# A change to a kernel

A Trainium2 kernel in Tile. Each change is traced through the code before it is run; then its result is given, and at the end why.

## The inputs

From the reference program:

~~~python
kernel_name = 'mk_adj_preln_d4_adj_64_76e23d'
~~~

The reference program's inputs, by name, type and shape:

~~~text
x: float32 [16, 1024, 64]
adj: float32 [16, 1024, 1024]
nodemask: bool [16, 1024]
L0_gnn_t: float32 []
L0_gnn_W1: float32 [128, 64]
L0_gnn_b1: float32 [64]
L0_gnn_W2: float32 [64, 64]
L0_gnn_b2: float32 [64]
L0_gnn_E1: float32 [128, 64]
L0_gnn_be1: float32 [64]
L0_gnn_E2: float32 [64, 1]
L0_gnn_be2: float32 [1]
L2_gnn_W1: float32 [64, 128]
L2_gnn_b1: float32 [128]
L2_gnn_W2: float32 [128, 64]
L2_gnn_b2: float32 [64]
L3_gnn_W_neighbors: float32 [64, 64]
L3_gnn_W_self: float32 [64, 64]
L3_gnn_bias: float32 [1, 64]
~~~

## The kernel

This version passes the check below. Parts that the changes do not touch are left out, as marked.

~~~python
from contextlib import ExitStack
import concourse.bass as bass
import concourse.tile as tile
from concourse import mybir
from concourse._compat import with_exitstack
F32 = mybir.dt.float32
F16 = mybir.dt.float16
BF = mybir.dt.bfloat16
I32 = mybir.dt.int32
U16 = mybir.dt.uint16
U8 = mybir.dt.uint8
AF = mybir.ActivationFunctionType
ALU = mybir.AluOpType
AX = mybir.AxisListType
P = 128
C = 64
NB = 8
N = 1024
G = 32
L = 32
NCG = 16
NK = 6
NP = 4
T_THRESH = 10.0
F_ID, F_SW, F_ROW, F_LIDX, F_SGN, F_S2, F_RK, F_END = 0, 128, 380, 385, 386, 387, 403, 915
B_SW, B_SW2, B_LB, B_END = 0, 252, 504, 3576
H_ID, H_OFF, H_ONE, H_G, H_PI, H_END = 0, 128, 256, 384, 516, 1028
I16 = mybir.dt.int16
GROUPS = [
# ... lines 30 to 35 left out
BIG = 1e30
E_ID, E_ONE, E_CAP, E_LOW, E_CN, E_HALF, E_Q, E_END = 0, 128, 256, 264, 272, 280, 288, 352
J_ID, J_BIG, J_OFF, J_ST, J_ROW, J_ONE, J_PI, J_NI, J_NEG, J_END = 0, 128, 256, 384, 896, 1920, 2048, 2176, 2184, 2312
PLACES = [21, 19, 17, 16, 15, 13, 12, 11]
PACKS, NPACK = [(0, 0, 21, 2, 64), (1, 0, 23, 1, 32), (1, 32, 24, 4, 24), (2, 0, 28, 10, 12)], 3
LISTS = [40, 24, 24, 16, 16, 16, 16, 16]
FIRST = [0, 40, 64, 112, 144, 176]
KB = 4
def _wanted(cap, low):
    places = set()
    for m in range(low, cap + 1):
        above = (cap + 1) // 2 - (m + 1) // 2
        places |= {above + k * (m - 1) // 4 for k in (1, 2, 3)} | {above - k * (1 - m) // 4 for k in (1, 2, 3)}
    return sorted(places)
def _network(cap, low, above):
    n = 1
    while n < cap:
# ... lines 53 to 64 left out
    live, kept = set(_wanted(cap, low)), []
# ... lines 66 to 73 left out
def _patterns(items):
# ... lines 75 to 93 left out
    return out
def _program(cap, low, above, homes):
    home, out = [0] * cap, []
    for layer, flips in zip(_network(cap, low, above), homes.split(), strict=True):
        pairs = sorted({(home[i], home[j]) for i, j, _, _ in layer})
        steps, moved = ([], []), []
        for (s, u), flip in zip(pairs, flips, strict=True):
            some = [c for c in layer if (home[c[0]], home[c[1]]) == (s, u)]
            for greater in (True, False):
                moves = flip in ("bi" if greater else "bj")
                to = (s if greater else u) ^ moves
                for first, dims in _patterns([(i, j) for i, j, a, b in some if (a if greater else b)]):
                    steps[0 if moves else 1].append((greater, s, u, to, first, dims))
                moved += [c[0 if greater else 1] for c in some if moves]
        for e in moved:
            home[e] ^= 1
        out += steps[0] + steps[1]
    return out, [(home[q], q, e) for e, q in enumerate(_wanted(cap, low))]
QT = sum(len(_wanted(cap, low)) * n for _, n, cap, low, *_ in GROUPS)
@with_exitstack
def general_path(ctx: ExitStack, tc: tile.TileContext, t: dict, out: bass.AP):
    nc = tc.nc
    x_in, adj, nodemask = t["x"], t["adj"], t["nodemask"]
    B = x_in.shape[0]
    const = ctx.enter_context(tc.tile_pool(name="const", bufs=1))
    loads = ctx.enter_context(tc.tile_pool(name="loads", bufs=3))
    graph = ctx.enter_context(tc.tile_pool(name="graph", bufs=1))
    nodes = ctx.enter_context(tc.tile_pool(name="nodes", bufs=2))
    srt = ctx.enter_context(tc.tile_pool(name="srt", bufs=2))
    wpool = ctx.enter_context(tc.tile_pool(name="wpool", bufs=2))
    work = ctx.enter_context(tc.tile_pool(name="work", bufs=2))
    rows = ctx.enter_context(tc.tile_pool(name="rows", bufs=1))
    psum = ctx.enter_context(tc.tile_pool(name="psum", bufs=1, space=bass.MemoryType.PSUM))
    dram = ctx.enter_context(tc.tile_pool(name="dram", bufs=2, space=bass.MemoryType.DRAM))
    def bank(dt=F32):
        return psum.tile([P, 2048 // mybir.dt.size(dt)], dt, tag="t", name="pt", bufs=2)
    def big(shape, dt):
        return work.tile(shape, dt, tag="big", name="big", bufs=4)
    def mid(shape, dt):
        return work.tile(shape, dt, tag="mid", name="mid", bufs=4)
    cf = const.tile([P, F_END], F32, name="cf")
    nc.sync.dma_start(cf, t["cf"])
    cb = const.tile([P, B_END], BF, name="cb")
    nc.scalar.dma_start(cb, t["cb"])
    ch = const.tile([P, H_END], F16, name="ch")
    nc.scalar.dma_start(ch, t["ch"])
    identf, identh = cf[:, F_ID:F_ID + P], ch[:, H_ID:H_ID + P]
# ... lines 141 to 147 left out
    def swin(table, o):
        return table[:, 124 - o:252 - o]
    sw_f, sw_b, sw_b256 = cf[:, F_SW:F_SW + 252], cb[:, B_SW:B_SW + 252], cb[:, B_SW2:B_SW2 + 252]
    eps = const.tile([P, 1], F32, name="eps")
    nc.vector.memset(eps, 1e-5)
    def weight(name, n):
        w = const.tile([n, t[name].shape[1]], F32, name=name)
        nc.gpsimd.dma_start(w, t[name])
        return w
    def column(name, n):
        w = const.tile([n, 1], F32, name=name)
        nc.gpsimd.dma_start(w, t[name].rearrange("(n o) -> n o", o=1))
        return w
    def along(name, src):
        w = const.tile([P, C], F32, name=name)
        nc.gpsimd.dma_start(w, bass.AP(tensor=src.tensor, offset=src.offset, ap=[[0, P], [1, C]]))
        return w[:, None, :].to_broadcast([P, NB, C])
    w01, w02 = weight("L0_gnn_W1", 2 * C), weight("L0_gnn_W2", C)
    b01, b02 = column("L0_gnn_b1", C), along("b02", t["L0_gnn_b2"])
    w21, w22 = weight("L2_gnn_W1", C), weight("L2_gnn_W2", P)
    b21, b22 = column("L2_gnn_b1", P), along("b22", t["L2_gnn_b2"])
    w3n, w3s = weight("L3_gnn_W_neighbors", C), weight("L3_gnn_W_self", C)
    b3 = along("b3", t["L3_gnn_bias"])
    mask8 = const.tile([B * NB, P], U8, name="mask8")
    nc.gpsimd.dma_start(mask8, nodemask.rearrange("b (i p) -> (b i) p", p=P))
    maskf = const.tile([B * NB, P], F32, name="maskf")
# ... lines 174 to 176 left out
    mask = const.tile([P, B, NB], F32, name="mask")
    nc.vector.tensor_copy(mask.rearrange("p b i -> p (b i)"), pm[:, :B * NB])
    def preln(x):
        ha = nodes.tile([P, NB, C + 1], F32, name="ha")
        s = nodes.tile([P, 4, NB], F32, name="stat")
# ... lines 182 to 194 left out
    def transposed(h, dst):
        for q in range(2):
            p = bank()
            for u in range(4):
                nc.tensor.transpose(p[:C, u * P:(u + 1) * P], h[:, 4 * q + u, :C], identf)
            nc.scalar.copy(dst[:, q * 512:(q + 1) * 512], p[:C, :])
    def messages(h, adjt, dst, p0):
        for q in range(2):
            p = bank()
            for j in range(NB):
                nc.tensor.matmul(p[p0:p0 + C, :], h[:, j, :C], adjt[:, j, q * 512:(q + 1) * 512],
                                 start=j == 0, stop=j == NB - 1)
            nc.scalar.copy(dst[:, q * 512:(q + 1) * 512], p[p0:p0 + C, :])
    def per_node(p, lhs, w):
        for i in range(NB):
            nc.tensor.matmul(p[:, i * C:(i + 1) * C], lhs[:, i * P:(i + 1) * P], w, start=True, stop=True)
        return p.rearrange("p (i c) -> p i c", c=C)
    def load_graph(b):
        adjt = graph.tile([P, NB, N], F32, name="adjt")
        validt = graph.tile([P, NB, N], F16, name="validt")
        rems = [work.tile([P, NB // 2, N], U8, tag="cd", name="rem") for _ in range(2)]
        for i in range(NB):
            a = loads.tile([P, N], F32, name="a")
# ... lines 218 to 232 left out
            si = nodes.tile([P, 2], I32, name="si")
            nc.vector.tensor_scalar(si[:, 0:1], cum[:, N - 1:N], 1.0, None, op0=ALU.add)
            nc.vector.tensor_scalar(si[:, 1:2], si[:, 0:1], 1, None, op0=ALU.arith_shift_right)
            sf = nodes.tile([P, 4], F32, name="sf")
# ... lines 237 to 255 left out
        deg = graph.tile([P, 3, NB], F32, name="deg")
# ... lines 257 to 264 left out
        ha = preln(x)
# ... lines 266 to 276 left out
    def layer1(x, adjt):
        ha = preln(x)
        den = nodes.tile([P, NB], F32, name="den")
# ... lines 280 to 299 left out
    def network(key, pay):
        def exchange(a, b, lo, hi, pa, pb, plo, phi, shape):
# ... lines 302 to 306 left out
            m = srt.tile([P, 512], F16, name="sm", bufs=1)
            d = srt.tile([P, 512], F16, name="sd", bufs=1)
# ... lines 309 to 317 left out
        def fresh():
            return (srt.tile([P, 512], F32, name="sk"),
                    None if pay is None else srt.tile([P, 512], F16, name="sp"))
        def step(size, mirror):
            nonlocal key, pay
            h = size // 2
            k2, p2 = fresh()
            def halves(v):
                if v is None:
                    return None, None
                v = v.rearrange("p (u v) -> p u v", v=size)
                return v[:, :, :h], (v[:, :, size - 1:h - 1:-1] if mirror else v[:, :, h:])
            (a, b), (lo, hi), (pa, pb), (plo, phi) = map(halves, (key, k2, pay, p2))
            exchange(a, b, lo, hi, pa, pb, plo, phi, (512 // size, h))
            key, pay = k2, p2
# ... lines 333 to 357 left out
    def rank_nodes(ha):
        key = srt.tile([P, 512], F32, name="sk")
# ... lines 360 to 374 left out
        scratch = dram.tile([G, C, L], F32, name="scratch")
# ... lines 376 to 378 left out
        split = srt.tile([P, 3, NCG, L], BF, name="split", bufs=1)
# ... lines 380 to 383 left out
        key = srt.tile([P, 512], F32, name="sk")
# ... lines 385 to 399 left out
        buk = srt.tile([P, NB, NCG, 4], F16, name="buk", bufs=1)
        bits = srt.tile([P, NP, NB, NCG, 4], F16, name="bits", bufs=1)
# ... lines 402 to 412 left out
    def positions(validt):
        kb = rows.tile([P, NK, N], F16, name="kb")
        kr = rows.tile([P, 512], F16, name="kr")
        coef = rows.tile([P, 512], F32, name="coef")
# ... lines 417 to 436 left out
    def bucket_weights(cg, buk, bits):
        bk = buk[:, :, cg, None, :]
        oh = wpool.tile([P, NB, G + 1, 4], BF, name="oh")
        nc.vector.tensor_tensor(oh, bk.to_broadcast([P, NB, G + 1, 4]),
                                iota_g[:, None].to_broadcast([P, NB, G + 1, 4]), ALU.is_equal)
        below = wpool.tile([P, NB, G, 4], BF, name="below")
        nc.vector.tensor_tensor(below, bk.to_broadcast([P, NB, G, 4]),
                                iota_g[:, None, 1:].to_broadcast([P, NB, G, 4]), ALU.is_lt)
        edge = wpool.tile([P, NB, G, 4], BF, name="edge", bufs=1)
        nc.vector.tensor_tensor(edge, oh[:, :, 1:], oh[:, :, :G], ALU.subtract)
        pieces = [wpool.tile([P, NB, G, 4], BF, name="piece", bufs=5) for _ in range(NP)]
# ... lines 448 to 452 left out
    def ts(o, a, s0, op0, s1=None, op1=None):
        if op1 is None:
            nc.vector.tensor_scalar(o, a, s0, None, op0=op0)
        else:
            nc.vector.tensor_scalar(o, a, s0, s1, op0=op0, op1=op1)
    SHR, AND = ALU.logical_shift_right, ALU.bitwise_and
    def bit_counts(w):
        c1, c2, c4, u = (rows.tile([P, 512], U16, name=n) for n in ("c1", "c2", "c4", "tmp"))
        tt = nc.vector.tensor_tensor
        ts(u, w, 1, SHR, 0x5555, AND)
        tt(c1, w, u, ALU.subtract)
        ts(u, c1, 2, SHR, 0x3333, AND)
        ts(c2, c1, 0x3333, AND)
        tt(c2, c2, u, ALU.add)
        ts(u, c2, 4, SHR)
        tt(c4, c2, u, ALU.add)
        ts(c4, c4, 0x0F0F, AND)
        return c1, c2, c4, u
    def select_bit(w0, w1, r):
        tt = nc.vector.tensor_tensor
        m, s, v = (rows.tile([P, 512], U16, name=n) for n in ("m", "s", "v"))
        def descend(n, first=False):
            tt(m, r, v, ALU.is_ge)
            tt(v, v, m, ALU.mult)
            tt(r, r, v, ALU.subtract)
            if first:
                ts(s, m, float(n), ALU.mult)
            else:
                ts(v, m, float(n), ALU.mult)
                tt(s, s, v, ALU.add)
# ... lines 483 to 489 left out
        top = rows.tile([P, 512], U16, name="top")
# ... lines 491 to 499 left out
        place = rows.tile([P, 512], BF, name="place", bufs=2)
        tt(place, s, top, ALU.add)
        return place
    def quantiles(ha, validt, split, buk, bits, kb, kr, coef):
        res = nodes.tile([P, NB, C], F32, name="res", bufs=1)
        for cgp in range(NCG // 2):
            acc = [psum.tile([P, 512], F32, name=n) for n in ("cu", "h0", "h1")]
            below_k = []
            for tl in range(4):
# ... lines 509 to 511 left out
                cd = work.tile([P, 2 + NP, 512], F16, name="cd")
                for i, w in enumerate(weights):
                    p = psum.tile([P, 512], F32, name="pg", bufs=2)
# ... lines 515 to 522 left out
                for k in range(NK):
                    pr = work.tile([P, 1 + NP, 512], BF, name="pr")
# ... lines 525 to 532 left out
            w0, w1, r = (rows.tile([P, 512], U16, name=n) for n in ("w0", "w1", "r"))
# ... lines 534 to 537 left out
            val = psum.tile([P, 512], F32, name="val")
            for tl in range(4):
                g, h = divmod(tl, 2)
                cg = 2 * cgp + g
                if h == 0:
                    tab = work.tile([P, 3, L, 4], BF, name="tab")
# ... lines 544 to 567 left out
            def part(v, h):
                v = v[:, 4 * h:4 * h + 4, :C].rearrange("p f (c g) -> p f g c", g=NCG)
                return v[:, :, 2 * cgp:2 * cgp + 2, :]
# ... lines 571 to 574 left out
        ha = preln(x)
        split, buk, bits = rank_nodes(ha)
        res = quantiles(ha, validt, split, buk, bits, *positions(validt))
        rt = big([P, N], F32)
        transposed(res, rt[:C])
        h1 = big([P, N], F32)
# ... lines 581 to 590 left out
        ha = preln(x)
# ... lines 592 to 602 left out
    for b in range(B):
        x = nodes.tile([P, NB, C], F32, name="x")
        nc.gpsimd.dma_start(x, x_in[b].rearrange("(i p) c -> p i c", p=P))
        adjt, validt, inv_deg = load_graph(b)
        layer0(x, adjt)
        layer1(x, adjt)
        layer2(b, x, validt)
        layer3(x, adjt, inv_deg)
        nc.gpsimd.dma_start(out[b].rearrange("(i p) c -> p i c", p=P), x)
@with_exitstack
def direct_path(ctx: ExitStack, tc: tile.TileContext, t: dict, out: bass.AP, flag):
    nc = tc.nc
    x_in, adj, nodemask = t["x"], t["adj"], t["nodemask"]
    B = x_in.shape[0]
    const = ctx.enter_context(tc.tile_pool(name="const", bufs=1))
    loads = ctx.enter_context(tc.tile_pool(name="loads", bufs=2))
    graph = ctx.enter_context(tc.tile_pool(name="graph", bufs=1))
    nodes = ctx.enter_context(tc.tile_pool(name="nodes", bufs=2))
    lists = ctx.enter_context(tc.tile_pool(name="lists", bufs=2))
    work = ctx.enter_context(tc.tile_pool(name="work", bufs=2))
    raws = ctx.enter_context(tc.tile_pool(name="raws", bufs=1))
    psum = ctx.enter_context(tc.tile_pool(name="psum", bufs=1, space=bass.MemoryType.PSUM))
    dram = ctx.enter_context(tc.tile_pool(name="dram", bufs=2, space=bass.MemoryType.DRAM))
    tt, ts, act = nc.vector.tensor_tensor, nc.vector.tensor_scalar, nc.scalar.activation
    cf = const.tile([P, E_END], F32, name="ef")
    nc.sync.dma_start(cf, t["ef"])
    ch = const.tile([P, J_END], F16, name="eh")
    nc.scalar.dma_start(ch, t["eh"])
    identf, onesf = cf[:, E_ID:E_ID + P], cf[:, E_ONE:E_ONE + P]
    cap8, low8, cn8, half8 = (cf[:, e:e + NB] for e in (E_CAP, E_LOW, E_CN, E_HALF))
    identh, big_i, offdiag, minus_i = (ch[:, e:e + P] for e in (J_ID, J_BIG, J_OFF, J_NEG))
    stair, pidx = ch[:, J_ST:J_ST + N // 2], ch[:, J_PI:J_PI + P]
    nid = ch[:, J_NI:J_NI + NB]
    jrow, onerow = ch[0:1, J_ROW:J_ROW + N], ch[0:1, J_ONE:J_ONE + P]
    cols = const.tile([P, 8], F32, name="cols")
    eps, none, wcol = cols[:, :1], cols[:, 1:3], cols[:, 3:6]
    nc.vector.memset(eps, 1e-5)
    bad = const.tile([P, NB], F32, name="bad")
    nc.vector.memset(bad, 0.0)
    over_all = const.tile([P, NB], F32, name="over_all")
    nc.vector.memset(over_all, 0.0)
    def weight(name, n):
        w = const.tile([n, t[name].shape[1]], F32, name=name)
        nc.gpsimd.dma_start(w, t[name])
        return w
    def column(name, n, twice=1):
        w = const.tile([twice * n, 1], F32, name=name)
        for u in range(twice):
            nc.gpsimd.dma_start(w[u * n:(u + 1) * n], t[name].rearrange("(n o) -> n o", o=1))
        return w
    def both_halves(name, apart=0):
        w = const.tile([P, t[name].shape[1] + apart], F32, name=name)
        if apart:
            nc.vector.memset(w, 0.0)
        for u in range(2):
            nc.gpsimd.dma_start(w[u * C:(u + 1) * C, u * apart:u * apart + t[name].shape[1]], t[name])
        return w
    def row(name, src):
        w = const.tile([1, C], F32, name=name)
        nc.gpsimd.dma_start(w, bass.AP(tensor=src.tensor, offset=src.offset, ap=[[C, 1], [1, C]]))
        return w[:, None, :].to_broadcast([1, NB, C])
    w01, w02 = weight("L0_gnn_W1", 2 * C), both_halves("L0_gnn_W2", C)
    b01, b02 = column("L0_gnn_b1", C, 2), row("b02", t["L0_gnn_b2"])
    w21, w22 = both_halves("L2_gnn_W1"), weight("L2_gnn_W2", P)
    b21, b22 = column("L2_gnn_b1", P), row("b22", t["L2_gnn_b2"])
    w3n, w3s = both_halves("L3_gnn_W_neighbors", C), both_halves("L3_gnn_W_self", C)
    b3 = row("b3", t["L3_gnn_bias"])
    mask8 = lists.tile([B * NB, P], U8, tag="nbt", name="mask8")
    nc.gpsimd.dma_start(mask8, nodemask.rearrange("b (i p) -> (b i) p", p=P))
    maskf = lists.tile([B * NB, P], F32, tag="ab", name="maskf")
    nc.vector.tensor_copy(maskf, mask8)
    pm = psum.tile([P, 512], F32, tag="t", name="pt", bufs=3)
    nc.tensor.transpose(pm[:, :B * NB], maskf, identf[:B * NB, :B * NB])
    mask = const.tile([P, B, NB], F32, name="mask")
    nc.vector.tensor_copy(mask.rearrange("p b i -> p (b i)"), pm[:, :B * NB])
    class Clock:
        dve = pe = act = pool = 0.0
    clk = Clock()
    def after(dve=0.0, pe=0.0, act=0.0, lat=0.3):
        clk.dve += dve
        at = clk.dve
        if pe:
            clk.pe = at = max(clk.pe, at) + pe
        if act:
            clk.act = at = max(clk.act, at) + act
        return at + lat
    def bank(dt=F32):
        return psum.tile([P, 2048 // mybir.dt.size(dt)], dt, tag="t", name="pt", bufs=3)
    def bank2():
        return psum.tile([P, N], F32, tag="t2", name="pt2", bufs=2)
    def big(u, shape):
        return work.tile(shape, F32, tag=f"big{u}", name="big", bufs=1)
    def mid(u, shape):
        return work.tile(shape, F32, tag=f"mid{u}", name="mid", bufs=2)
    def preln(u, x, ha):
        s = nodes.tile([P, 4, NB], F32, name="stat")
        xc = mid(u, [P, NB, C])
        sq = mid(u, [P, NB, C])
        nc.vector.tensor_reduce(s[:, 0], x, AX.X, ALU.add)
        ts(s[:, 1], s[:, 0], 1.0 / C, None, op0=ALU.mult)
        tt(xc, x, s[:, 1, :, None].to_broadcast([P, NB, C]), ALU.subtract)
        act(sq, xc, AF.Square)
        yield after(1.5, act=0.65, lat=1.2)
        nc.vector.tensor_reduce(s[:, 2], sq, AX.X, ALU.add)
        act(s[:, 3], s[:, 2], AF.Sqrt, bias=eps, scale=1.0 / C)
        yield after(0.7, act=1.0, lat=1.5)
        nc.vector.reciprocal(s[:, 2], s[:, 3])
        tt(xc, xc, s[:, 2, :, None].to_broadcast([P, NB, C]), ALU.mult)
        act(ha[:, :, :C], xc, AF.Relu)
        yield after(0.9, act=0.65)
    def transposed(h, dst):
        for q in range(2):
            p = bank()
            for u in range(4):
                nc.tensor.transpose(p[:C, u * P:(u + 1) * P], h[:, 4 * q + u, :C], identf)
            nc.scalar.copy(dst[:, q * 512:(q + 1) * 512], p[:C, :])
        clk.pe = max(clk.pe, clk.dve) + 3
        clk.act = max(clk.act, clk.pe) + 1.2
    def messages(h, adjt, dst, p0, n=C):
        p = bank2()
        for j in range(NB):
            for q in range(2):
                s = slice(q * 512, (q + 1) * 512)
                nc.tensor.matmul(p[p0:p0 + n, s], h[:, j, :n], adjt[:, j, s], start=j == 0, stop=j == NB - 1)
        nc.scalar.copy(dst, p[p0:p0 + n, :])
    def paired(hs, dst):
        p = bank()
        for q in range(4):
            for e, h in enumerate(hs):
                nc.tensor.matmul(p[:, q * P:(q + 1) * P], h[:, 2 * q:2 * q + 2, :].rearrange("p u c -> p (u c)"), identf,
                                 start=e == 0, stop=e == len(hs) - 1)
        nc.scalar.copy(dst, p)
        clk.pe = max(clk.pe, clk.dve) + 2.0 * len(hs)
        clk.act = max(clk.act, clk.pe) + 0.7
    def per_node(p, lhs, w, n, bias=None, x=None):
        o = NB // n * C
        v = p.rearrange("p (i c) -> p i c", c=C)
        if bias is not None:
            nc.tensor.matmul(v, onesf[:1], bias, start=True, stop=False)
        if x is not None:
            nc.tensor.matmul(v, identf, x, start=False, stop=False)
        for i in range(n):
            nc.tensor.matmul(p[:, i * o:(i + 1) * o], lhs[:, i * P:(i + 1) * P], w, start=bias is None,
                             stop=bias is None or i == n - 1)
        return v
    def even(v, u):
        return v.rearrange("c (q u p) -> c u q p", u=2, p=P)[:, u]
    marks = []
    slots = const.tile([1, 8], F32, name="mark")
    opened = const.tile([1, 2], F32, name="gate")
    def gate():
        if not marks or clk.dve > marks[-1] + 3.0:
            k = len(marks)
            nc.vector.memset(slots[:, k % 8:k % 8 + 1], 0.0)
            clk.dve += 0.15
            nc.gpsimd.tensor_copy(opened[:, k % 2:k % 2 + 1], slots[:, k % 8:k % 8 + 1])
            marks.append(clk.dve)
    state = [dict() for _ in range(B)]
    done = set()
    queued = []
    def load_rows(k):
        if k < B * NB // 2:
            a = loads.tile([P, 2, N], F32, name="a", bufs=2)
            nc.sync.dma_start(a, adj[k // 4, k % 4 * 2 * P:(k % 4 + 1) * 2 * P, :].rearrange("(u p) n -> p u n", p=P))
            queued.extend((a[:, 0], a[:, 1]))
    def adjacency(b):
        g = state[b]
        adjt = graph.tile([P, NB, N], F32, name="adjt")
        nb = graph.tile([P, NB, N], F16, name="nb")
        mn = nodes.tile([P, 3, NB], F32, name="mn")
# ... lines 773 to 790 left out
        g.update(adjt=adjt, at=clk.act)
        done.add(("rows", b))
        si = nodes.tile([P, 2, NB], I32, name="si")
        sf = nodes.tile([P, 4, NB], F32, name="sf")
# ... lines 795 to 804 left out
        gone = graph.tile([P, NB, N], F16, name="gone")
        signs = nodes.tile([P, NB], F32, name="signs", bufs=1)
        def flipped(i):
            nbt = lists.tile([P, NB, P], F16, name="nbt")
            act(nbt, adjt[:, :, i * P:(i + 1) * P], AF.Sign, accum_out=signs[:, i:i + 1])
            return nbt
        nbt = flipped(0)
        waiting = None
        for i in range(NB):
# ... lines 814 to 821 left out
            for q in range(2):
                s = slice(q * 512, (q + 1) * 512)
                act(gone[:, i, s], p[:, s], AF.Abs, bias=sf[:, 2 + q, i:i + 1], scale=2.0)
            nbt = following
            ready = after(0, pe=3.7, act=2.4, lat=3.0)
            if waiting:
                yield waiting[1]
                ts(gone[:, waiting[0], :], gone[:, waiting[0], :], sf[:, 1, waiting[0]:waiting[0] + 1], -1.0,
                   op0=ALU.is_equal, op1=ALU.mult)
                clk.dve += 0.5
            waiting = (i, ready)
        yield waiting[1]
        ts(gone[:, waiting[0], :], gone[:, waiting[0], :], sf[:, 1, waiting[0]:waiting[0] + 1], -1.0,
           op0=ALU.is_equal, op1=ALU.mult)
        clk.dve += 0.5
        tt(signs, signs, mn[:, 2], ALU.subtract)
        tt(over_all, over_all, signs, ALU.add)
        keys_d = dram.tile([N, N], F16, name="keys_d")
        ms = nodes.tile([P, NB], F32, name="ms")
        for i in range(NB):
            p = bank2()
            for q in range(2):
                s = slice(q * 512, (q + 1) * 512)
                nc.tensor.matmul(p[:, s], big_i, nb[:, i, s], start=True, stop=False)
                nc.tensor.matmul(p[:, s], big_i, gone[:, i, s], start=False, stop=False)
                nc.tensor.matmul(p[:, s], onerow, jrow[:, s], start=False, stop=False)
                for j in range(4 * q, 4 * q + 4):
                    d = slice(j * P, (j + 1) * P)
                    nc.tensor.matmul(p[:, d], gone[:, j, i * P:(i + 1) * P], big_i, start=False,
                                     stop=j == 4 * q + 3 and i // 4 != q)
                if i // 4 == q:
                    nc.tensor.matmul(p[:, i * P:(i + 1) * P], identh, big_i, start=False, stop=True)
            if b:
                act(nb[:, i, :], p, AF.Relu)
            else:
                ts(nb[:, i, :], p, 0.0, None, op0=ALU.max)
            if i % 2:
                nc.sync.dma_start(keys_d[(i - 1) * P:(i + 1) * P].rearrange("(u p) n -> p u n", p=P), nb[:, i - 1:i + 1])
            act(p, p, AF.Sign, accum_out=ms[:, i:i + 1])
            yield after(0, pe=4.5, act=2.3) - 4.0
        mv = nodes.tile([P, NB], F32, name="mv", bufs=1)
        act(mv, ms, AF.Copy, bias=512.0, scale=0.5)
        yield clk.act + 2.0
        key = nodes.tile([P, NB], F32, name="key", bufs=1)
        nc.vector.scalar_tensor_tensor(key, ms, 512.0, cn8, op0=ALU.mult, op1=ALU.add)
        neg = nodes.tile([P, NB], F32, name="neg", bufs=1)
        ts(neg, key, -1.0, None, op0=ALU.mult)
        p = bank2()
        for q in range(2):
            spread = lists.tile([P, 4, P], F32, tag="ab", name="spread")
            tt(spread, identf[:, None, :].to_broadcast([P, 4, P]),
               key[:, 4 * q:4 * q + 4, None].to_broadcast([P, 4, P]), ALU.mult)
            nc.tensor.matmul(p[:, q * 512:(q + 1) * 512], onesf, spread.rearrange("p j m -> p (j m)"),
                             start=True, stop=True)
        over = nodes.tile([P, NB], F32, name="over", bufs=1)
        for i in range(NB):
            sink = lists.tile([P, N], F16, tag="ab", name="sink")
            act(sink, p, AF.Sign, bias=neg[:, i:i + 1], accum_out=over[:, i:i + 1])
        yield after(1.6, pe=1.3, act=10.5, lat=2.0)
        pos = nodes.tile([P, NB], I32, name="pos", bufs=5)
        ts(pos, over, 0.5, 511.5, op0=ALU.mult, op1=ALU.add)
        pi = nodes.tile([P, 2, NB], I32, name="pi", bufs=1)
        ts(pi[:, 0], pos, P - 1, None, op0=ALU.bitwise_and)
        ts(pi[:, 1], pos, 7, None, op0=ALU.arith_shift_right)
        ph = nodes.tile([P, 2, NB], F16, name="ph", bufs=1)
        nc.vector.tensor_copy(ph, pi)
        low = lists.tile([P, NB, P], F16, tag="ab", name="low")
        tt(low, pidx[:, None, :].to_broadcast([P, NB, P]), ph[:, 0, :, None].to_broadcast([P, NB, P]), ALU.is_equal)
        high = nodes.tile([P, NB, NB], F16, name="high", bufs=1)
        tt(high, pidx[:, None, :NB].to_broadcast([P, NB, NB]), ph[:, 1, :, None].to_broadcast([P, NB, NB]),
           ALU.is_equal)
        both = nodes.tile([P, 2, NB, NB], F16, name="both", bufs=1)
        tt(both[:, 0], high, nid[:, :, None].to_broadcast([P, NB, NB]), ALU.mult)
        tt(both[:, 1], high, mv[:, :, None].to_broadcast([P, NB, NB]), ALU.mult)
        p = bank()
        for i in range(NB):
            nc.tensor.matmul(p[:, :2 * NB].rearrange("p (s k) -> p s k", k=NB), low[:, i, :], both[:, :, i, :],
                             start=i == 0, stop=i == NB - 1)
        m = nodes.tile([P, NB], F32, name="m", bufs=3)
        nc.scalar.copy(m, p[:, NB:2 * NB])
        yield after(2.3, pe=1.2, act=0.2) + 1.5
        node = nodes.tile([P, NB], I32, name="node", bufs=3)
        nc.vector.tensor_copy(node, p[:, :NB])
        clk.dve += 0.1
        g.update(pos=pos, node=node, m=m, keys_d=keys_d)
        done.add(("keys", b))
    def neighbour_lists(b):
        g = state[b]
        ks = []
        def load_keys(i):
            if i < NB:
                k = lists.tile([P, N], F16, name="k", bufs=KB)
                nc.gpsimd.indirect_dma_start(k, None, g["keys_d"],
                                             bass.IndirectOffsetOnAxis(ap=g["node"][:, i:i + 1], axis=0))
                clk.pool = max(clk.pool, clk.dve) + 1.3
                ks.append((k, clk.pool + 3.5))
        gate()
        for i in range(KB):
            load_keys(i)
        index = lists.tile([P, FIRST[-1]], I32, name="index")
        pack_d = dram.tile([NPACK, P], I32, name="pack_d")
        pack = nodes.tile([P, NPACK], I32, name="pack")
        g.update(index=index, pack=pack)
        m = g["m"]
        for i in range(NB):
# ... lines 927 to 930 left out
            yield at
            nc.vector.max(out=eights[0], in_=src)
            clk.dve += 1.15
            yield clk.dve
            less, before = src.bitcast(I16), None
            for r in range(1, LISTS[i] // 8):
# ... lines 937 to 942 left out
                most = nodes.tile([P, 8], U16, name="most")
                nc.vector.max(out=most, in_=less.bitcast(U16))
                ts(eights[r], most.bitcast(I16), 0.0, least, op0=ALU.min, op1=ALU.add)
                clk.dve += 1.8
                yield clk.dve
            load_keys(i + KB)
            if i + 1 == GROUPS[k][0] + n:
                e, z = FIRST[k], FIRST[k + 1]
                to, of = (v[:, e:z].rearrange("p (s u i) -> p u s i", u=2, i=n) for v in (index, found))
                less = nodes.tile([P, 32], F32, name="less", bufs=1)[:, :(z - e) // 2]
# ... lines 953 to 964 left out
        s = nodes.tile([P, 2, NB], F32, name="s")
# ... lines 966 to 969 left out
        above = nodes.tile([P, 2, NB], I32, name="above")
# ... lines 971 to 974 left out
        at = nodes.tile([P, 3, NB], F32, name="at")
        for k in range(3):
            nc.vector.scalar_tensor_tensor(at[:, k], s[:, 1], (k + 1) / 4, s[:, 0], op0=ALU.mult, op1=ALU.add)
        far = lists.tile([P, 3, QT], F32, name="far", bufs=1)
# ... lines 979 to 988 left out
        yield after(1.7, act=1.7)
        while b >= 2 and ("sorts", b - 2) not in done:
            yield None
        wts = lists.tile([P, QT], F32, name="wts", bufs=2)
# ... lines 993 to 995 left out
        g.update(wts=wts)
        done.add(("lists", b))
    def layers(b):
        g = state[b]
        adjt = g["adjt"]
        x = nodes.tile([P, NB, C], F32, name="x", bufs=3)
        nc.sync.dma_start(x, x_in[b].rearrange("(i p) c -> p i c", p=P))
        yield max(g["at"], clk.dve + 3)
        ha = nodes.tile([P, NB, C + 1], F32, name="ha")
# ... lines 1005 to 1008 left out
        yield after(0, pe=10.5, act=1.1)
# ... lines 1010 to 1013 left out
        act(th, p, AF.Tanh, bias=b01)
        p = per_node(bank(), th, w02, 4, b02, x)
        nc.scalar.copy(x, p)
        yield after(0, pe=3.4, act=2.1) + 7.0
        ha = nodes.tile([P, NB, C + 1], F32, name="ha")
# ... lines 1019 to 1028 left out
        adjt_d = dram.tile([NB, P, N], F32, name="adjt_d", bufs=5)
        deg = nodes.tile([P, 3, NB], F32, name="deg", bufs=5)
# ... lines 1031 to 1035 left out
        yield after(0, pe=14.0, act=1.1) + 6.0
        clk.act += 10
        den = nodes.tile([P, NB, 1], F32, name="den")
# ... lines 1039 to 1044 left out
        ha = nodes.tile([P, NB, C], F32, name="h2", bufs=3)
# ... lines 1046 to 1053 left out
        g.update(x=x, h2=ha, inv_deg=deg[:, 2], adjt_d=adjt_d, rows_at=clk.dve + 4)
        done.add(("layers", b))
    def gathers(b):
# ... lines 1057 to 1060 left out
        for k, (b0, n, cap, *_) in enumerate(GROUPS):
            while ("index", b, k) not in done or not (b == 0 or ("sort", b - 1, k) in done):
                yield None
            raw = raws.tile([P, cap, n * C], F32, name=f"raw{k}")
            clk.pool = max(clk.pool, clk.dve)
            for i in range(n):
                for s in (PLACES[b0 + i], PLACES[b0 + i] + 1):
                    if s < cap:
                        z = raw[:, s:cap:2, i * C:(i + 1) * C]
                        nc.scalar.copy(z, none[:, s % 2:s % 2 + 1, None].to_broadcast([P, (cap - s + 1) // 2, C]))
                        clk.act = max(clk.act, clk.dve) + 0.2 + (cap - s + 1) // 2 * C / 1400
            if k == 0:
                packed = nodes.tile([P, NPACK * C], F32, name="packed", bufs=1)
                rows_d = dram.tile([NPACK, P, C], F32, name="rows_d")
            for s in range(cap):
                if s % (4 // n) == 0 and s < PLACES[b0]:
                    gate()
                if k == 0 and s == 4:
                    for l, size in enumerate(sizes):
                        nc.gpsimd.indirect_dma_start(packed[:size, l * C:(l + 1) * C], None, h_ds[b % 3],
                                                     bass.IndirectOffsetOnAxis(ap=g["pack"][:size, l:l + 1], axis=0))
                        clk.pool += 1.39
                if k == 0 and s == 11:
                    for l, size in enumerate(sizes):
                        nc.sync.dma_start(rows_d[l, :size], packed[:size, l * C:(l + 1) * C])
                if k == 0 and s == 17:
                    for l, p0, s0, ns, nn in PACKS:
                        nc.sync.dma_start(raw[:nn, s0:s0 + ns, :],
                                          rows_d[l, p0:p0 + ns * nn].rearrange("(n s) c -> n s c", s=ns))
                for i in range(n):
                    if s >= PLACES[b0 + i]:
                        continue
                    clk.pool += 1.39
                    at = FIRST[k] + s * n + i
                    nc.gpsimd.indirect_dma_start(raw[:, s, i * C:(i + 1) * C], None, h_ds[b % 3],
                                                 bass.IndirectOffsetOnAxis(ap=g["index"][:, at:at + 1], axis=0))
                if (s + 1) % (4 // n) == 0:
                    yield clk.pool - 5
            g[f"raw{k}"] = (raw, clk.pool + 4)
            done.add(("gather", b, k))
        done.add(("gathers", b))
    def view(v, first, dims, w):
        a = v[:, first, :]
        ap = [a.ap[0], *[[s * w, c] for c, s in dims if c > 1], [1, w]]
        if len(ap) > 2 and ap[-2][0] == w:
            ap[-2:] = [[1, w * ap[-2][1]]]
        return bass.AP(tensor=a.tensor, offset=a.offset, ap=ap)
    def sorts(b):
        g = state[b]
        agg_d = dram.tile([N, C], F32, name="agg_d")
        agg = nodes.tile([P, NB, C], F32, name="agg", bufs=1)
        for k, (b0, n, cap, low, *_) in enumerate(GROUPS):
            while ("gather", b, k) not in done:
                yield None
            raw, at = g.pop(f"raw{k}")
            yield at
            w = n * C
            other = work.tile([P, cap, w], F32, tag="other", name="other", bufs=1)
            two = (raw, other)
            program, places = programs[k]
            for greater, s, u, to, (i, j), dims in program:
                vi = [(c, di) for c, di, _ in dims]
                vj = [(c, dj) for c, _, dj in dims]
                tt(view(two[to], *((i, vi) if greater else (j, vj)), w), view(two[s], i, vi, w),
                   view(two[u], j, vj, w), ALU.max if greater else ALU.min)
                size = w
                for c, *_ in dims:
                    size *= c
                clk.dve += 0.085 + size / 960
                yield clk.dve
            o = sum(len(_wanted(kk, ll)) * m for _, m, kk, ll, *_ in GROUPS[:k])
            wv = g["wts"][:, o:o + len(places) * n].rearrange("p (q i) -> p q i", i=n)
            half = nodes.tile([P, C], F32, name="half", bufs=1)
            sums = [agg[:, b0 + ii] for ii in range(n)] if n == 2 else [agg[:, b0], half]
            for e, (s, i, j) in enumerate(places):
                for ii in range(n):
                    v, wq = two[s][:, i, ii * C:(ii + 1) * C], wv[:, j, ii:ii + 1]
                    to = sums[ii if n == 2 else e % 2]
                    if e < 3 - n:
                        ts(to, v, wq, None, op0=ALU.mult)
                    else:
                        nc.vector.scalar_tensor_tensor(to, v, wq, to, op0=ALU.mult, op1=ALU.add)
                    clk.dve += 0.14
                yield clk.dve
            if n == 1:
                tt(agg[:, b0], agg[:, b0], half, ALU.add)
                clk.dve += 0.14
            done.add(("sort", b, k))
            yield clk.dve
        yield clk.dve + 2
        nc.sync.dma_start(agg_d.rearrange("(i p) c -> p i c", p=P), agg)
        g.update(agg_d=agg_d, agg_at=clk.dve + 4)
        done.add(("sorts", b))
    def tail(b):
        g = state[b]
        x, ha, adjt_d = g["x"], g["h2"], g["adjt_d"]
        yield g["agg_at"]
        res = nodes.tile([P, NB, C], F32, name="res", bufs=1)
        for i in range(NB):
            nc.gpsimd.indirect_dma_start(res[:, i, :], None, g["agg_d"],
                                         bass.IndirectOffsetOnAxis(ap=g["pos"][:, i:i + 1], axis=0))
        clk.pool = max(clk.pool, clk.dve) + 10.5
        yield clk.pool + 3.5
        rt = mid(1, [P, 512])
        paired((ha, res), rt)
        h1 = big(1, [P, N])
        for u in range(2):
            p = bank()
            nc.tensor.matmul(p, w21[u * C:(u + 1) * C], rt[u * C:(u + 1) * C], start=True, stop=True)
            act(even(h1, u), p.rearrange("p (q m) -> p q m", m=P), AF.Relu, bias=b21)
        y = per_node(bank(), h1, w22, 8, b22)
        yield after(0, pe=6.5, act=2.1) + 6.0
        o = mid(1, [P, NB, C])
        tt(o, y, mask[:, b, :, None].to_broadcast([P, NB, C]), ALU.mult)
        tt(x, x, o, ALU.add)
        clk.dve += 1.4
        ats = []
        def load_part(k):
            if k < NB:
                a = loads.tile([P, N], F32, name="at", bufs=3)
                nc.sync.dma_start(a, adjt_d[k])
                ats.append(a)
        for k in range(3):
            load_part(k)
        ha = nodes.tile([P, NB, C], F32, name="ha")
        yield from preln(1, x, ha)
        ht = mid(1, [P, 512])
        paired((ha,), ht)
        nc.scalar.copy(x, per_node(bank(), ht, w3s, 4, b3, x))
        yield after(0, pe=3.5, act=0.6, lat=3.0)
        p = psum.tile([P, 512], F32, name="tm")
        for j in range(NB):
            for q in range(2):
                nc.tensor.matmul(p[q * C:(q + 1) * C, :], ha[:, j, :], even(ats[j], q),
                                 start=j == 0, stop=j == NB - 1)
            load_part(j + 3)
            clk.pe = max(clk.pe, clk.dve) + 1.3
            if j < NB - 1:
                yield clk.dve + 4.0
        mt = mid(1, [P, 512])
        nc.scalar.copy(mt, p)
        yield after(0, act=0.6) + 0.1
        zn = per_node(bank(), mt, w3n, 4)
        yield after(0, pe=2.6, lat=5.0)
        o = mid(1, [P, NB, C])
        tt(o, zn, g["inv_deg"][:, :, None].to_broadcast([P, NB, C]), ALU.mult)
        tt(x, x, o, ALU.add)
        clk.dve += 1.4
        yield clk.dve + 6
        nc.sync.dma_start(out[b].rearrange("(i p) c -> p i c", p=P), x)
        state[b].clear()
        done.add(("tail", b))
    for k, w in enumerate((0.25, 0.5, 0.25)):
        nc.vector.memset(wcol[:, k:k + 1], w)
    nc.vector.memset(none[:, :1], BIG)
    nc.vector.memset(none[:, 1:], 0.0)
    sizes = [max(p0 + ns * nn for l, p0, _, ns, nn in PACKS if l == k) for k in range(NPACK)]
    found = const.tile([P, FIRST[-1]], F32, name="found")
    nc.vector.memset(found, 0.0)
    programs = [_program(*group[2:]) for group in GROUPS]
    edge = lists.tile([1, 2, C], F32, tag="ab", name="edge")
    nc.vector.memset(edge[:, 0], 0.0)
    nc.vector.memset(edge[:, 1], BIG)
    h_ds = [dram.tile([N + 2, C], F32, name=f"h_d{k}", bufs=1) for k in range(3)]
    for h_d in h_ds:
        nc.gpsimd.dma_start(h_d[:1], edge[:, 0])
        nc.gpsimd.dma_start(h_d[N + 1:], edge[:, 1])
    def over_graphs(step, *needs):
        for b in range(B):
            while any(b >= back and (what, b - back) not in done for what, back in needs):
                yield None
            yield from step(b)
    streams = [
# ... lines 1234 to 1237 left out
        over_graphs(neighbour_lists, ("keys", 0), ("gathers", 2), ("sorts", 3)),
        over_graphs(sorts, ("lists", 0)),
    ]
    for k in range(2):
        load_rows(k)
    with tc.manual_schedule():
        ready = [0.0] * len(streams)
        while streams:
            soonest = None
            for k, at in enumerate(ready):
                if at is not None and at > clk.dve:
                    soonest = at if soonest is None else min(at, soonest)
                    continue
# ... lines 1251 to 1254 left out
                ready[k] = said
                if said is not None:
                    break
            else:
                assert soonest is not None
                clk.dve = soonest
    one = nodes.tile([P, 2], F32, name="one", bufs=1)
    nc.vector.tensor_reduce(one[:, :1], over_all, AX.X, ALU.add)
    ts(one[:, :1], one[:, :1], -1.0, float(B * NB), op0=ALU.mult, op1=ALU.add)
    nc.vector.tensor_reduce(one[:, 1:], bad, AX.X, ALU.max)
    tt(one[:, :1], one[:, :1], one[:, 1:], ALU.add)
    p = bank()
    nc.tensor.matmul(p[:1, :1], one[:, :1], onesf[:, :1], start=True, stop=True)
    ts(flag, p[:1, :1], 1.0, None, op0=ALU.min)
@with_exitstack
def kernel_body(ctx: ExitStack, tc: tile.TileContext, t: dict, out: bass.AP):
    nc = tc.nc
    pool = ctx.enter_context(tc.tile_pool(name="flag", bufs=1))
    flag = pool.tile([1, 1], I32, name="flag")
    direct_path(tc, t, out, flag)
    many = nc.values_load(flag[:1, :1], min_val=0, max_val=P)
    with tc.If(many > 0):
        general_path(tc, t, out)
def _constants():
    import numpy as np
    p = np.arange(P)
    ef = np.zeros((P, E_END), np.float32)
    ef[p, E_ID + p] = 1
    ef[:, E_ONE:E_ONE + P] = 1
    e = E_Q
    for b0, n, cap, low, *_ in GROUPS:
        ef[:, E_CAP + b0:E_CAP + b0 + n] = PLACES[b0:b0 + n]
        ef[:, E_LOW + b0:E_LOW + b0 + n] = low
        ef[:, E_HALF + b0:E_HALF + b0 + n] = (cap + 1) // 2
        for q in _wanted(cap, low):
            ef[:, e] = q
            e += 1
    for _, _, s0, ns, nn in PACKS:
        ef[:nn, E_CAP] = s0 + ns
    ef[:, E_CN:E_CN + NB] = 512 * N + N - 1 - (p[:, None] + P * np.arange(NB))
    eh = np.zeros((P, J_END), np.float32)
    eh[p, J_ID + p] = 1
    eh[p, J_BIG + p] = 2048
    eh[p, J_NEG + p] = -1
    eh[:, J_OFF:J_OFF + P] = 1
    eh[p, J_OFF + p] = 0
    eh[:, J_ST:J_ST + N // 2] = p[:, None] < np.arange(N // 2)
    eh[p, J_ST + p] = 2050
    eh[0, J_ROW:J_ROW + N] = np.arange(N) - 2047
    eh[0, J_ONE:J_ONE + P] = 1
    eh[:, J_PI:J_PI + P] = p
    eh[:, J_NI:J_NI + NB] = p[:, None] + P * np.arange(NB)
    return {**_general_constants(), "ef": ef, "eh": eh.astype(np.float16)}
def _general_constants():
    import ml_dtypes
    import numpy as np
    p = np.arange(P)
    cf = np.zeros((P, F_END), np.float32)
    cf[p, F_ID + p] = 1
    cf[p, F_SW + 124 + p % 4] = 1
    k = p % 32 // 4
    used = k < NK
    q = np.where(used, k // 2 + 1, 0)
    w = np.where(used, np.array([0.25, 0.5, 0.25, 0])[np.minimum(k // 2, 3)], 0)
    cf[:, F_ROW] = q
    cf[:, F_ROW + 1] = np.where(used, 3 * (k % 2), 0) - q
    cf[:, F_ROW + 2] = -q
    cf[:, F_ROW + 3] = np.where(k % 2, w, -w) / 4
    cf[:, F_ROW + 4] = np.where(k % 2, 0, w)
    cf[:, F_LIDX] = p // 4
    cf[:, F_SGN] = np.where(p < C, 1024, -1024)
    col = p % 64 // 32 * 8 + p // 64 * 4 + p % 4
    cf[p[used], F_S2 + col[used]] = 1
    f = np.arange(512)
    cf[:C, F_RK:F_RK + 512] = f
    cf[C:, F_RK:F_RK + 512] = f - 1023
    cb = np.zeros((P, B_END), np.float32)
    cb[p, B_SW + 124 + p % 4] = 1
    cb[p, B_SW2 + 124 + p % 4] = 256
    for tl in range(4):
        for i in range(NK):
            for c in range(P):
                cb[32 * tl + 4 * i + c % 4, B_LB + (6 * tl + i) * P + c] = 1
    ch = np.zeros((P, H_END), np.float32)
    ch[p, H_ID + p] = 1
    ch[:, H_OFF:H_OFF + P] = 1
    ch[p, H_OFF + p] = 0
    ch[:, H_ONE:H_ONE + P] = 1
    ch[:, H_G:H_G + 132] = np.repeat(np.arange(-1, G), 4)
    ch[:C, H_PI:H_PI + 512] = f
    ch[C:, H_PI:H_PI + 512] = 512 + f
    return {"cf": cf, "cb": cb.astype(ml_dtypes.bfloat16), "ch": ch.astype(np.float16)}
_INS = ['x', 'adj', 'nodemask', 'L0_gnn_W1', 'L0_gnn_b1', 'L0_gnn_W2', 'L0_gnn_b2', 'L2_gnn_W1', 'L2_gnn_b1',
        'L2_gnn_W2', 'L2_gnn_b2', 'L3_gnn_W_neighbors', 'L3_gnn_W_self', 'L3_gnn_bias']
def kernel(**inputs):
    import numpy as _np
# ... lines 1351 to 1359 left out
    for name, a in given.items():
        arrays[f"in_{name}_dram"] = a
        t[name] = nc.dram_tensor(f"in_{name}_dram", a.shape, _mybir.dt.from_np(a.dtype), kind="ExternalInput").ap()
    out = nc.dram_tensor("out_0_dram", given["x"].shape, _mybir.dt.float32, kind="ExternalOutput").ap()
# ... lines 1364 to 1368 left out
~~~

## The check

Each version is built for the chip and then run in the instruction-level simulator with its race detector on. The run must end, and the outputs must be finite and agree with the reference within bounds. A version can fail by a data race, a semaphore race, a deadlock, NaN or inf, wrong values, a read of memory that it has not written, or a refusal by the build. The simulator fills memory that was never written with NaN and refuses most reads of bytes that still belong to an earlier tile. Tile gives a tile its slot at its first write; tiles of one tag take their slots in the order in which the code first writes them, while other ready work may be reordered; a deadlock over slots is found when the kernel is built.

## Change 1, to the kernel above

~~~diff
--- before.py
+++ after.py
@@ -632,7 +632,7 @@
     cap8, low8, cn8, half8 = (cf[:, e:e + NB] for e in (E_CAP, E_LOW, E_CN, E_HALF))
     identh, big_i, offdiag, minus_i = (ch[:, e:e + P] for e in (J_ID, J_BIG, J_OFF, J_NEG))
     stair, pidx = ch[:, J_ST:J_ST + N // 2], ch[:, J_PI:J_PI + P]
-    nid = ch[:, J_NI:J_NI + NB]
+    nid, iota = ch[:, J_NI:J_NI + NB], ch[:, J_ROW:J_ROW + N]
     jrow, onerow = ch[0:1, J_ROW:J_ROW + N], ch[0:1, J_ONE:J_ONE + P]
     cols = const.tile([P, 8], F32, name="cols")
     eps, none, wcol = cols[:, :1], cols[:, 1:3], cols[:, 3:6]
@@ -669,7 +669,7 @@
     b3 = row("b3", t["L3_gnn_bias"])
     mask8 = lists.tile([B * NB, P], U8, tag="nbt", name="mask8")
     nc.gpsimd.dma_start(mask8, nodemask.rearrange("b (i p) -> (b i) p", p=P))
-    maskf = lists.tile([B * NB, P], F32, tag="ab", name="maskf")
+    maskf = lists.tile([B * NB, P], F32, tag="nbt", name="maskf")
     nc.vector.tensor_copy(maskf, mask8)
     pm = psum.tile([P, 512], F32, tag="t", name="pt", bufs=3)
     nc.tensor.transpose(pm[:, :B * NB], maskf, identf[:B * NB, :B * NB])
@@ -868,24 +868,24 @@
         ts(neg, key, -1.0, None, op0=ALU.mult)
         p = bank2()
         for q in range(2):
-            spread = lists.tile([P, 4, P], F32, tag="ab", name="spread")
+            spread = lists.tile([P, 4, P], F32, tag="nbt", name="spread")
             tt(spread, identf[:, None, :].to_broadcast([P, 4, P]),
                key[:, 4 * q:4 * q + 4, None].to_broadcast([P, 4, P]), ALU.mult)
             nc.tensor.matmul(p[:, q * 512:(q + 1) * 512], onesf, spread.rearrange("p j m -> p (j m)"),
                              start=True, stop=True)
         over = nodes.tile([P, NB], F32, name="over", bufs=1)
         for i in range(NB):
-            sink = lists.tile([P, N], F16, tag="ab", name="sink")
+            sink = lists.tile([P, N], F16, tag="nbt", name="sink")
             act(sink, p, AF.Sign, bias=neg[:, i:i + 1], accum_out=over[:, i:i + 1])
         yield after(1.6, pe=1.3, act=10.5, lat=2.0)
-        pos = nodes.tile([P, NB], I32, name="pos", bufs=5)
+        pos = nodes.tile([P, NB], I32, name="pos", bufs=1)
         ts(pos, over, 0.5, 511.5, op0=ALU.mult, op1=ALU.add)
         pi = nodes.tile([P, 2, NB], I32, name="pi", bufs=1)
         ts(pi[:, 0], pos, P - 1, None, op0=ALU.bitwise_and)
         ts(pi[:, 1], pos, 7, None, op0=ALU.arith_shift_right)
         ph = nodes.tile([P, 2, NB], F16, name="ph", bufs=1)
         nc.vector.tensor_copy(ph, pi)
-        low = lists.tile([P, NB, P], F16, tag="ab", name="low")
+        low = lists.tile([P, NB, P], F16, tag="nbt", name="low")
         tt(low, pidx[:, None, :].to_broadcast([P, NB, P]), ph[:, 0, :, None].to_broadcast([P, NB, P]), ALU.is_equal)
         high = nodes.tile([P, NB, NB], F16, name="high", bufs=1)
         tt(high, pidx[:, None, :NB].to_broadcast([P, NB, NB]), ph[:, 1, :, None].to_broadcast([P, NB, NB]),
@@ -902,8 +902,10 @@
         yield after(2.3, pe=1.2, act=0.2) + 1.5
         node = nodes.tile([P, NB], I32, name="node", bufs=3)
         nc.vector.tensor_copy(node, p[:, :NB])
+        place = nodes.tile([P, NB], F32, name="place", bufs=5)
+        ts(place, p[:, :NB], -2047.0, None, op0=ALU.add)
         clk.dve += 0.1
-        g.update(pos=pos, node=node, m=m, keys_d=keys_d)
+        g.update(place=place, node=node, m=m, keys_d=keys_d)
         done.add(("keys", b))
     def neighbour_lists(b):
         g = state[b]
@@ -1107,7 +1109,6 @@
         return bass.AP(tensor=a.tensor, offset=a.offset, ap=ap)
     def sorts(b):
         g = state[b]
-        agg_d = dram.tile([N, C], F32, name="agg_d")
         agg = nodes.tile([P, NB, C], F32, name="agg", bufs=1)
         for k, (b0, n, cap, low, *_) in enumerate(GROUPS):
             while ("gather", b, k) not in done:
@@ -1130,6 +1131,8 @@
                 yield clk.dve
             o = sum(len(_wanted(kk, ll)) * m for _, m, kk, ll, *_ in GROUPS[:k])
             wv = g["wts"][:, o:o + len(places) * n].rearrange("p (q i) -> p q i", i=n)
+            while b and ("back", b - 1) not in done:
+                yield None
             half = nodes.tile([P, C], F32, name="half", bufs=1)
             sums = [agg[:, b0 + ii] for ii in range(n)] if n == 2 else [agg[:, b0], half]
             for e, (s, i, j) in enumerate(places):
@@ -1147,29 +1150,34 @@
                 clk.dve += 0.14
             done.add(("sort", b, k))
             yield clk.dve
-        yield clk.dve + 2
-        nc.sync.dma_start(agg_d.rearrange("(i p) c -> p i c", p=P), agg)
-        g.update(agg_d=agg_d, agg_at=clk.dve + 4)
+        g.update(agg=agg)
         done.add(("sorts", b))
     def tail(b):
         g = state[b]
         x, ha, adjt_d = g["x"], g["h2"], g["adjt_d"]
-        yield g["agg_at"]
-        res = nodes.tile([P, NB, C], F32, name="res", bufs=1)
-        for i in range(NB):
-            nc.gpsimd.indirect_dma_start(res[:, i, :], None, g["agg_d"],
-                                         bass.IndirectOffsetOnAxis(ap=g["pos"][:, i:i + 1], axis=0))
-        clk.pool = max(clk.pool, clk.dve) + 10.5
-        yield clk.pool + 3.5
+        yield clk.dve + 1.0
+        agg = g["agg"]
+        p = psum.tile([P, 512], F32, name="tm")
+        for q in range(4):
+            nc.tensor.matmul(p[:, q * P:(q + 1) * P], ha[:, 2 * q:2 * q + 2, :].rearrange("p u c -> p (u c)"), identf,
+                             start=q == 0, stop=False)
+        clk.pe = max(clk.pe, clk.dve) + 2
+        for k in range(NB):
+            for u in range(2):
+                hot = lists.tile([P, 512], F32, name="hot")
+                ts(hot.rearrange("p (q m) -> p q m", m=P), even(iota, u), g["place"][:, k:k + 1], None, op0=ALU.is_equal)
+                nc.tensor.matmul(p[u * C:(u + 1) * C, :], agg[:, k, :], hot, start=False, stop=k == NB - 1)
+            yield after(0.8, pe=1.5) - 1.5
+        done.add(("back", b))
         rt = mid(1, [P, 512])
-        paired((ha, res), rt)
+        nc.scalar.copy(rt, p)
         h1 = big(1, [P, N])
         for u in range(2):
             p = bank()
             nc.tensor.matmul(p, w21[u * C:(u + 1) * C], rt[u * C:(u + 1) * C], start=True, stop=True)
             act(even(h1, u), p.rearrange("p (q m) -> p q m", m=P), AF.Relu, bias=b21)
         y = per_node(bank(), h1, w22, 8, b22)
-        yield after(0, pe=6.5, act=2.1) + 6.0
+        yield after(0, pe=6.5, act=3.2) + 6.0
         o = mid(1, [P, NB, C])
         tt(o, y, mask[:, b, :, None].to_broadcast([P, NB, C]), ALU.mult)
         tt(x, x, o, ALU.add)
@@ -1218,7 +1226,7 @@
     found = const.tile([P, FIRST[-1]], F32, name="found")
     nc.vector.memset(found, 0.0)
     programs = [_program(*group[2:]) for group in GROUPS]
-    edge = lists.tile([1, 2, C], F32, tag="ab", name="edge")
+    edge = lists.tile([1, 2, C], F32, tag="nbt", name="edge")
     nc.vector.memset(edge[:, 0], 0.0)
     nc.vector.memset(edge[:, 1], BIG)
     h_ds = [dram.tile([N + 2, C], F32, name=f"h_d{k}", bufs=1) for k in range(3)]
@@ -1300,7 +1308,7 @@
     eh[p, J_OFF + p] = 0
     eh[:, J_ST:J_ST + N // 2] = p[:, None] < np.arange(N // 2)
     eh[p, J_ST + p] = 2050
-    eh[0, J_ROW:J_ROW + N] = np.arange(N) - 2047
+    eh[:, J_ROW:J_ROW + N] = np.arange(N) - 2047
     eh[0, J_ONE:J_ONE + P] = 1
     eh[:, J_PI:J_PI + P] = p
     eh[:, J_NI:J_NI + NB] = p[:, None] + P * np.arange(NB)
~~~

### Trace

1. The diff in order.
- `iota = ch[:, J_ROW:J_ROW + N]`: a new [128, 1024] F16 view of `ch`.
- `maskf`, `spread`, `sink`, `low`, `edge`: tag "ab" becomes "nbt" in `lists`, bufs 2.
- `pos`: bufs 5 to 1. New `place` [P, 8] F32, bufs 5, computed from PSUM as node minus 2047. In `g`, `place` replaces `pos`.
- `sorts`: `agg_d` and its DMA go; a wait for ("back", b-1) comes in; `g["agg"]` is stored.
- `tail`: `res` and eight indirect gathers go; a one-hot matmul accumulation in PSUM tag "tm" comes in, with `hot` [P, 512] F32, bufs 2.
- `rt` is copied from that bank; a clock estimate changes.
- `_constants`: J_ROW is filled on all 128 rows.

2. Who writes `iota`? `eh[:, J_ROW:J_ROW + N] = np.arange(N) - 2047` fills columns 896 to 1919 of every row, and `nc.scalar.dma_start(ch, t["eh"])` loads them. J_ST ends at 896 and J_ONE starts at 1920, so no neighbour is overwritten. Values run from -2047 to -1024, integers that F16 holds exactly. The printed `jrow` still takes row 0 only, with unchanged contents.

3. Does `place` match? Column i of `low`/`both` puts node id `nid` at sorted position pos: the partition is pos & 127 and the column pos >> 7. So `p[:, :NB]` at [s, k] is the node at sorted position 128k+s. `place` is that minus 2047: node 0 gives -2047, node 1023 gives -1024. The comparison is between exact numbers, with an F32 [P,1] scalar. VectorE may read F32 PSUM, and the output is in SBUF.

4. Is the scatter the inverse of the removed gather? Before, `res[p,i] = agg_d[pos[p,i]]`, where row 128k+s of `agg_d` was `agg[s,k]`. Now p[uC+c, qP+m] gains the sum over s of agg[s,k,c] times (node[s,k] == (2q+u)·128+m). `even(iota, u)` splits N as (q u p): for u=0, q=0 it gives nodes 0..127; for u=1, q=0 nodes 128..255; for u=1, q=3 nodes 896..1023. `hot` viewed as [P, 4, 128] has that same shape. Over k = 0..7 each node is hit once when the positions are a permutation. `paired` also placed feature c of chunk 2q+u at partition uC+c and column qP+m, so the `rt` layout is unchanged.

5. PSUM bits: does `start=q == 0` suffice? q=0 writes columns 0..127 on 128 partitions. The Trainium skill's PSUM page says that such a first matmul clears the bits of the whole 2 KiB bank in every quadrant written, here all four. q=1 (128..255), q=2 and q=3 (384..511) find clear bits and overwrite. Then all 512 columns have set bits in all quadrants. The trip k=0, u=0 adds on partitions 0..63, and u=1 on 64..127, with `start=False`. k=4 does likewise, and k=7 carries stop for each half. No second start falls inside the group, and stale values are never added.

6. Operands of those matmuls: `agg[:, k, :]` is [128, 64] F32 and `hot` [128, 512] F32, output 64 x 512 F32, one bank. The output starts at partition 0 or 64, legal column tile positions. Both use all 128 rows, so the page's hazard of differing row tiles in one bank does not arise.

7. The "tm" bank is a single buffer, now used twice per `tail`. The first tile's last reader is `nc.scalar.copy(rt, p)`, written well before the second "tm" tile, whose own last reader is `nc.scalar.copy(mt, p)`. That precedes the next graph's first one. Other streams use "t" (3 banks) and "t2" (2 x 2 banks): 3+4+1 = 8 banks, unchanged. Yields between the k trips admit other PE work only in other banks. Closed.

8. Could 0 times a value of `agg` yield NaN? Only Inf or NaN would. Each `agg[:, b0+ii]` is written by the place loop or, for n == 1, finished by adding `half`. The pads are 1e30 and 0.0, with weights printed as fractions; their full derivation is left out. 1e30 times zero is zero. Old rows of `agg` all went through an identity matmul too, where a non-finite row would already have spread. No new source appears.

9. `agg` has one slot, and `sorts(b)` calls tile() before `tail(b-1)` has written its reads. Does that steal the slot? The slot comes at the first write, inside the loop over `places`, after `while b and ("back", b - 1) not in done`. `done.add(("back", b))` follows the k=7 matmuls. So `agg(1)` is first written after every read of `agg(0)` in code order, and Tile makes DVE wait for PE. For b=0 the wait is skipped, and no earlier tile exists.

10. Can that wait stall the streams? `sorts(b)` needs `tail(b-1)` to reach k=7. Up to there `tail(b-1)` needs `x`, `h2`, `place` and `agg` of b-1, all made by earlier steps, plus completion of `tail(b-2)`. None needs sorts of b. While `sorts` yields None, a started `tail` yields numbers, so `soonest` exists or the tail runs. The wait is reached only after group 0's whole network, leaving passes in which `tail` can start. Its needs line is left out, but the old `yield g["agg_at"]` evaluated at entry required sorts to be finished, so `g["agg"]` exists. No cycle.

11. Tag "nbt" in order: `mask8`, `maskf`, `edge`, then nbt tiles, `spread` x2, `sink` x8, `low`, and the next graph's nbt. `edge` takes `mask8`'s slot, free after the tensor_copy. The first nbt takes `maskf`'s, free after the transpose; the second waits for edge's DMAs, already issued. In the loop two nbt tiles are live, filling both slots. `spread` 0 and 1 come after the loop's PE reads. `sink` has no reader, and `low` is read by matmuls before the next graph begins. Every release is earlier in code order. The middle of the nbt loop is partly left out.

12. `hot`: 16 tiles per graph over two slots; tile 2 waits for the matmul of tile 0, already in the PE stream. Tile supplies DVE/PE semaphores in both directions.

13. `pos` with one buffer: its printed readers are the two `ts` into `pi`, immediately after. `place` keeps the depth of five and the same graph lifetime as `pos` had, ending in `tail`. A use of `g["pos"]` in left-out lines cannot be seen.

14. Space: each listed "ab" tile is at most 2 KiB, so the tag's two slots free 4 KiB; `hot` takes 4 KiB. "nbt" was already 8·128·2 = 2 KiB per slot, and no newcomer exceeds that. `res` frees 2 KiB. `place` adds what `pos` drops, within one slot. No growth.

15. Removed waits: the gathers' dependency on `agg_d` goes with both accesses, and the DVE-to-PE dependency on `agg` replaces it.

16. Weighing: no fault is established. The riskiest new access is the partial-column start in "tm" followed by `start=False` matmuls; `start=q == 0` on a 128-partition output closes it, since it clears the whole bank. Next is the one-slot `agg`, closed by the "back" wait. The forecast is a pass, with residual risk in left-out lines.

Verdict before the run: it passes the check (chance of passing: 87 in 100).

### Result

The version passed the check. It also gave the right result on a Trainium2 chip.

## Why change 1 passed

A near version deadlocked:

~~~text
DeadlockException: Deadlock detected!
Tile agg_2899 (needed by I-3295, InstTensorScalarPtr from kernel.py::1141) is waiting for a slot of tag 'agg' (without tag= or offset=, a tile's tag is its name) of pool 'nodes' (bufs=1); all of that tag's slots are held by agg_1281.
Tile pt2_3209 (needed by I-3210, InstMatmult from kernel.py::845) is waiting for a slot of tag 't2' of pool 'psum' (bufs=2); all of that tag's slots are held by pt2_2902, pt2_3167.
If the tiles on a line above must be live at the same time, raise bufs= for their tag or give some of them another tag.
  line 1369, in kernel: with _tile.TileContext(nc) as tc:
~~~

From that version to this one:

~~~diff
--- before.py
+++ after.py
@@ -664,5 +664,5 @@
     w01, w02 = weight("L0_gnn_W1", 2 * C), both_halves("L0_gnn_W2", C)
     b01, b02 = column("L0_gnn_b1", C, 2), row("b02", t["L0_gnn_b2"])
-    w21, w22 = weight("L2_gnn_W1", C), weight("L2_gnn_W2", P)
+    w21, w22 = both_halves("L2_gnn_W1"), weight("L2_gnn_W2", P)
     b21, b22 = column("L2_gnn_b1", P), row("b22", t["L2_gnn_b2"])
     w3n, w3s = both_halves("L3_gnn_W_neighbors", C), both_halves("L3_gnn_W_self", C)
@@ -1132,4 +1132,6 @@
             o = sum(len(_wanted(kk, ll)) * m for _, m, kk, ll, *_ in GROUPS[:k])
             wv = g["wts"][:, o:o + len(places) * n].rearrange("p (q i) -> p q i", i=n)
+            while b and ("back", b - 1) not in done:
+                yield None
             half = nodes.tile([P, C], F32, name="half", bufs=1)
             sums = [agg[:, b0 + ii] for ii in range(n)] if n == 2 else [agg[:, b0], half]
@@ -1156,22 +1158,23 @@
         yield clk.dve + 1.0
         agg = g["agg"]
-        p = bank2()
-        for i in range(NB):
-            nc.tensor.matmul(p[:C, i * P:(i + 1) * P], ha[:, i, :], identf, start=i % 4 == 0, stop=False)
-        clk.pe = max(clk.pe, clk.dve) + 3.3
+        p = psum.tile([P, 512], F32, name="tm")
+        for q in range(4):
+            nc.tensor.matmul(p[:, q * P:(q + 1) * P], ha[:, 2 * q:2 * q + 2, :].rearrange("p u c -> p (u c)"), identf,
+                             start=q == 0, stop=False)
+        clk.pe = max(clk.pe, clk.dve) + 2
         for k in range(NB):
-            for q in range(2):
+            for u in range(2):
                 hot = lists.tile([P, 512], F32, name="hot")
-                ts(hot, iota[:, q * 512:(q + 1) * 512], g["place"][:, k:k + 1], None, op0=ALU.is_equal)
-                nc.tensor.matmul(p[:C, q * 512:(q + 1) * 512], agg[:, k, :], hot, start=False, stop=k == NB - 1)
+                ts(hot.rearrange("p (q m) -> p q m", m=P), even(iota, u), g["place"][:, k:k + 1], None, op0=ALU.is_equal)
+                nc.tensor.matmul(p[u * C:(u + 1) * C, :], agg[:, k, :], hot, start=False, stop=k == NB - 1)
             yield after(0.8, pe=1.5) - 1.5
+        done.add(("back", b))
+        rt = mid(1, [P, 512])
+        nc.scalar.copy(rt, p)
         h1 = big(1, [P, N])
-        for q in range(2):
-            s = slice(q * 512, (q + 1) * 512)
-            rt = mid(1, [C, 512])
-            nc.scalar.copy(rt, p[:C, s])
-            pq = bank()
-            nc.tensor.matmul(pq, w21, rt, start=True, stop=True)
-            act(h1[:, s], pq, AF.Relu, bias=b21)
+        for u in range(2):
+            p = bank()
+            nc.tensor.matmul(p, w21[u * C:(u + 1) * C], rt[u * C:(u + 1) * C], start=True, stop=True)
+            act(even(h1, u), p.rearrange("p (q m) -> p q m", m=P), AF.Relu, bias=b21)
         y = per_node(bank(), h1, w22, 8, b22)
         yield after(0, pe=6.5, act=3.2) + 6.0
~~~

The easiest place to break was `agg`, one slot (`bufs=1`), now read directly by `tail`. Tile gives the slot at the first write, and under `tc.manual_schedule()` each engine issues its instructions in the order written; DVE writes both `agg` and the `hot` tiles that the matmuls on `agg[:, k, :]` need, so with one slot graph b's first write into `agg` must stand in program order after the `hot` writes for the previous graph's matmuls, or it blocks DVE ahead of them. The lines `while b and ("back", b - 1) not in done: yield None`, placed before that write, and `done.add(("back", b))`, placed after the k loop, secure this.

The near version lacked both. Its message shows `agg_2899` waiting at the InstTensorScalarPtr I-3295 while `agg_1281` holds the only slot. The holder is likely the previous graph's `agg`, with reads issued later by `tail`.

The message's second line is tag 't2'. In the near version `tail` took `p = bank2()` and kept it open over eight yields. Meanwhile another stream asked for `pt2_3209` at I-3210, while `pt2_2902` (likely `tail`'s, numbered just after `agg_2899`) and `pt2_3167` held both slots. The passing version accumulates in `name="tm"`, a tag that only `tail` uses in the printed lines. It also packs the result into one bank, which is why `w21` comes from `both_halves`. Tile's slot rule and the message decide the near case. Which of the two waits alone would deadlock was not run.

The trace in hindsight. The forecast was right. Step 9 decided it, with step 7 for the PSUM slots and step 10 for the progress of the streams. Step 16 ranked the partial start in "tm" as riskiest and `agg` second; the near version's run shows that slots were the place that broke. Steps 8, 10, 11, 13 and 14 lean on left-out lines: the derivation of `wts`, the needs of the streams, the middle of the nbt loop, and other uses of `g["pos"]` or of tag "ab". The passing build, simulator run and separately reported chip run settle these doubts for this version and these inputs.

To carry over. When, under `tc.manual_schedule()`, a change lets a later stage read a single-slot tile directly, check that every read of the old tile is issued before the next first write of its tag; when it keeps a PSUM tile open over yields, check that the held tag keeps enough free slots for the interleaved streams that need it.
